# A change to a kernel

A Trainium2 kernel in raw Bass. Each change is traced through the code before it is run; then its result is given, and at the end why.

## The inputs

From the reference program:

~~~python
kernel_name = 'mk_gps_d2_gnn_r16_a771d1'
~~~

The reference program's inputs, by name, type and shape:

~~~text
x: float32 [625, 1024]
src: int32 [20000]
dst: int32 [20000]
edge_type_8: int32 [20000]
L0_gnn_weight: float32 [8, 1024, 1024]
L0_gnn_root: float32 [1024, 1024]
L0_gnn_bias: float32 [1024]
L0_gnn_w_gate: float32 [2048, 1024]
L0_gnn_b_gate: float32 [1024]
L0_mix_Wq: float32 [1024, 1024]
L0_mix_bq: float32 [1024]
L0_mix_Wk: float32 [1024, 1024]
L0_mix_bk: float32 [1024]
L0_mix_Wv: float32 [1024, 1024]
L0_mix_bv: float32 [1024]
L0_mix_Wo: float32 [1024, 1024]
L0_mix_bo: float32 [1024]
L0_ffn_q_nw: float32 [255, 1024]
L0_ffn_q_nb: float32 [255]
L0_ffn_q_w1: float32 [256, 1024, 16]
L0_ffn_q_b1: float32 [256, 16]
L0_ffn_q_w2: float32 [256, 16, 1024]
L0_ffn_q_b2: float32 [256, 1024]
L0_ffn_k_nw: float32 [255, 1024]
L0_ffn_k_nb: float32 [255]
L0_ffn_k_w1: float32 [256, 1024, 16]
L0_ffn_k_b1: float32 [256, 16]
L0_ffn_k_w2: float32 [256, 16, 1024]
L0_ffn_k_b2: float32 [256, 1024]
L0_ffn_v_nw: float32 [255, 1024]
L0_ffn_v_nb: float32 [255]
L0_ffn_v_w1: float32 [256, 1024, 16]
L0_ffn_v_b1: float32 [256, 16]
L0_ffn_v_w2: float32 [256, 16, 1024]
L0_ffn_v_b2: float32 [256, 1024]
L0_ffn_f_nw: float32 [255, 1024]
L0_ffn_f_nb: float32 [255]
L0_ffn_f_w1: float32 [256, 1024, 16]
L0_ffn_f_b1: float32 [256, 16]
L0_ffn_f_w2: float32 [256, 16, 1024]
L0_ffn_f_b2: float32 [256, 1024]
L1_gnn_W: float32 [1024, 1024]
L1_gnn_b: float32 [1024]
L1_mix_Wq: float32 [1024, 1024]
L1_mix_bq: float32 [1024]
L1_mix_Wk: float32 [1024, 1024]
L1_mix_bk: float32 [1024]
L1_mix_Wv: float32 [1024, 1024]
L1_mix_bv: float32 [1024]
L1_mix_Wo: float32 [1024, 1024]
L1_mix_bo: float32 [1024]
L1_ffn_index_b: int32 [128]
L1_ffn_index_t: int32 [128]
L1_ffn_sw1: float32 [512, 1024]
L1_ffn_sb1: float32 [512]
L1_ffn_sw2: float32 [512, 1024]
L1_ffn_sb2: float32 [512]
L1_ffn_sw3: float32 [1024, 512]
L1_ffn_sb3: float32 [1024]
L1_ffn_s_ln_g: float32 [512]
L1_ffn_s_ln_b: float32 [512]
L1_ffn_sg_w: float32 [1, 1024]
L1_ffn_sg_b: float32 [1]
L1_ffn_eg_w: float32 [8, 1024]
L1_ffn_eg_b: float32 [8]
L1_ffn_exp_bias: float32 [8]
L1_ffn_ew1: float32 [8, 512, 1024]
L1_ffn_eb1: float32 [8, 512]
L1_ffn_ew2: float32 [8, 512, 1024]
L1_ffn_eb2: float32 [8, 512]
L1_ffn_ew3: float32 [8, 1024, 512]
L1_ffn_eb3: float32 [8, 1024]
L1_ffn_sel_ln_g: float32 [512]
L1_ffn_sel_ln_b: float32 [512]
~~~

## The kernel

This version passes the check below. Parts that the changes do not touch are left out, as marked.

~~~python
from contextlib import ExitStack
import concourse.bass as bass
from concourse import mybir
F32 = mybir.dt.float32
F32R = mybir.dt.float32r
F16 = mybir.dt.float16
I32 = mybir.dt.int32
U32 = mybir.dt.uint32
ALU = mybir.AluOpType
ACT = mybir.ActivationFunctionType
AX = mybir.AxisListType
N = 625
NT = 5
TP = 628
TH = 314
D = 1024
KD = 8
NE = 20000
EJ = 160
# ... lines 20 to 25 stand in the diff
    for t in ts:
        if t is None:
            continue
        if isinstance(t, list):
            yield from flat(t)
        else:
            yield t
class Lane:
    def __init__(self, sem, soft=False):
        self.sem, self.n, self.steps, self.passed, self.soft = sem, 0, [], {}, soft
    def wait(self, *tickets):
        for sem, v in flat(tickets):
            k = id(sem)
            if self.passed.get(k, 0) < v:
                self.passed[k] = v
                self.steps.append(lambda e, s=sem, v=v: e.wait_ge(s, v))
    def do(self, fn, *tickets):
        self.wait(*tickets)
        self.n += 1
        self.steps.append(lambda e: fn(e).then_inc(self.sem, 1))
        return (self.sem, self.n)
    def quiet(self, fn, *tickets):
        self.wait(*tickets)
        self.steps.append(fn)
    def dma(self, slot, out, in_, *tickets):
        before, sem, ticket = slot.next(self)
        self.wait(before, *tickets)
        self.steps.append(lambda e: e.dma_start(out, in_).then_inc(sem, 16))
        return ticket
    def rows(self, slot, pair, few, *tickets):
        before, sem, ticket = slot.next(self)
# ... lines 57 to 68 left out
        self.steps.append((lambda e: fit(e, (32, 48, 64))) if few else lambda e: start(e, None))
# ... lines 70 to 73 left out
    def scatter(self, slot, dst, idx, src, last, *tickets, few=None):
        return self.rows(slot, lambda r: (dst, bass.IndirectOffsetOnAxis(idx[:r], 0), src[:r], None, last), few,
                         *tickets)
    def run(self, e):
        for s in self.steps:
            s(e)
class Chain:
# ... lines 81 to 89 left out
    def queue(self):
        for lane in self.lanes:
            lane.wait(self.ready)
            lane.steps.append(lambda e, lane=lane: self.run(e, lane))
    def run(self, e, lane):
        v = self.value[id(lane)] = e.value_load(self.flag, min_val=0, max_val=1)
        with e.If(v > 0):
# ... lines 97 to 99 left out
            for times, steps in self.parts:
                ns, nd = len(steps), sum(d for _, _, d in steps)
                if times == 1:
                    self.steps(e, lane, steps, base, 16 * dmas, 0)
                else:
                    with e.Fori(0, times) as i:
                        self.steps(e, lane, steps, i * ns + base, i * (16 * nd) + 16 * dmas, i)
# ... lines 107 to 110 left out
    def steps(self, e, lane, steps, base, dmas, i):
        d = 0
        for k, (l, fn, is_dma) in enumerate(steps):
# ... lines 114 to 122 left out
class Region:
    def __init__(self, nc, ctx, name, words):
        with nc.sbuf_tensor(name, [128, words], F32) as f:
            pass
# ... lines 127 to 129 left out
class Carve:
    def __init__(self, mem, start, end):
        self.mem, self.at, self.end = mem, start, end
    def both(self, words):
        at = slice(self.at, self.at + words)
        self.at += words
        assert self.at <= self.end
        return self.mem.f[:, at], self.mem.r[:, at]
    def __call__(self, words, dt=F32):
        f, r = self.both(words)
        return r if dt is F32R else f if dt is F32 else f.bitcast(dt)
# ... lines 141 to 149 left out
        before = (c.sem, c.n) if c.n else None
# ... lines 151 to 169 left out
def tt(L, out, a, b, op, *w):
    return L.do(lambda e: e.tensor_tensor(out, a, b, op), *w)
def ts(L, out, a, s1, op0, *w, s2=None, op1=None):
    if op1 is None:
        return L.do(lambda e: e.tensor_scalar(out, a, s1, None, op0=op0), *w)
    return L.do(lambda e: e.tensor_scalar(out, a, s1, s2, op0=op0, op1=op1), *w)
def stt(L, out, a, s, b, op0, op1, *w):
    return L.do(lambda e: e.scalar_tensor_tensor(out, a, s, b, op0=op0, op1=op1), *w)
def cpy(L, out, a, *w):
    return L.do(lambda e: e.tensor_copy(out, a), *w)
# ... lines 180 to 183 left out
def red(L, out, a, op, *w):
    return L.do(lambda e: e.tensor_reduce(out, a, axis=AX.X, op=op), *w)
# ... lines 186 to 199 left out
class Kernel:
    def __init__(self, nc, ctx, I, out, upto):
        self.nc, self.ctx, self.I, self.out, self.upto = nc, ctx, I, out, upto
        sem = lambda n: ctx.enter_context(nc.semaphore(n))
        self.V, self.A, self.T, self.P, self.S = [Lane(sem("count_" + n), n == "gpsimd") for n in
                                                  ("vector", "scalar", "tensor", "gpsimd", "sync")]
        self.sem = sem
        self.lanes = [self.V, self.A, self.T, self.P, self.S]
# ... lines 208 to 212 left out
        self.X = sb("X", 10048)
        self.Y = sb("Y", 10240)
        self.G = sb("G", 14336)
        self.C = sb("C", 2200)
        self.ps = ctx.enter_context(nc.psum_tensor("ps", [128, 8, 512], F32))
# ... lines 218 to 229 left out
    def const(self, words, dt=F32):
        c = Carve(self.C, self.cpos, 2200)
# ... lines 232 to 234 left out
    def mark(self, name):
        pass
# ... lines 237 to 240 left out
    def lend(self, raws, *free):
        self.lent += raws
        self.spare += [(x, list(free), self.slot()) for x in raws]
# ... lines 244 to 248 left out
    def load(self):
# ... lines 250 to 263 left out
        self.inload.append((s, raw, slot, self.S.dma(slot, raw, self.chunks[i], free), spare))
        return True
    def split(self):
# ... lines 267 to 277 left out
        v = [tt(self.V, lo[:, :n], raw[:, :n], hi[:, :n], ALU.subtract, a)]
        if self.share:
            v.append(tt(self.P, lo[:, n:], raw[:, n:], hi[:, n:], ALU.subtract, a))
        self.inring.append((hi, lo, v, s))
        if any(raw is x for x in self.lent):
            self.spare.append((raw, v, slot))
        return True
    def prep(self, n):
        while self.load():
            pass
# ... lines 288 to 292 left out
    def consts(self):
        V, P = self.V, self.P
        m = Carve(self.G, 6880, 8192)
        it, row, col, s0 = m(128, I32), m(640, I32), m(1, I32), self.Y[:16, 0:1024].bitcast(I32)
        self.ident = self.const(128)
        self.tri = self.const(64, F16)
        self.ones16 = self.const(64, F16)
        self.iota = self.const(320, F16)
# ... lines 301 to 315 left out
        cpy(P, self.iota, row, q)
        cpy(P, self.iotap, col, r)
# ... lines 318 to 322 left out
        pads = self.pads(self.X, mset(P, self.zero, 0.0))
# ... lines 324 to 326 left out
        ts(P, self.valid, self.tok1, float(N), ALU.is_le, w, pads)
        def rest():
            s1 = P.do(lambda e: e.iota(s0, [[8, 2], [1, 8], [0, 64]], base=0, channel_multiplier=-1), (P.sem, P.n))
            self.ready = ts(P, self.sel[:16, :], s0, 0.0, ALU.is_equal, s1)
        return rest
# ... lines 332 to 339 left out
    def newton(self, r, v, eps, tmp, *w):
        V = self.V
        a = stt(V, tmp, v, eps, r, ALU.add, ALU.mult, *w)
        a = stt(V, tmp, tmp, -0.5, r, ALU.mult, ALU.mult, a)
        return stt(V, r, tmp, 1.5, r, ALU.add, ALU.mult, a)
    def root(self, mv, M, w):
        return act(self.A, mv[:M, 2:3], mv[:M, 1:2], ACT.Sqrt, w, bias=self.eps[:M, :])
    def norm_scale(self, mv, w):
        V = self.V
# ... lines 349 to 351 left out
        return stt(V, q[2], q[0], -1.0, q[3], ALU.mult, ALU.mult, a)
# ... lines 353 to 357 left out
    def split_T(self, src, M, t, hi, lo, *w, banks=(5, 6, 7)):
# ... lines 359 to 361 left out
        for q in range(2):
# ... lines 363 to 369 left out
            c = (slice(None), slice(4 * q, 4 * q + 4), slice(t * 128, t * 128 + M))
            a = acopy(self.A, hi[c], p, pe)
            v = tt(self.V, lo[c], p, hi[c], ALU.subtract, a)
# ... lines 373 to 382 left out
        for _, fn in now:
# ... lines 384 to 442 left out
    def bcast(self, dst, src, slot, *w):
        return self.S.dma(slot, dst, src.partition_broadcast(128), *w)
# ... lines 445 to 448 left out
    def input_tiles(self, XN, S0, st, mvs, rest):
        V, A, P, S, G = self.V, self.A, self.P, self.S, self.G
        xh, xl = self.xk(self.X)
        x = [self.Y[:, 5160 + t * D:5160 + (t + 1) * D] for t in range(4)] + [G[:, 0:D]]
        xn = [G[:, (1 + t) * D:(2 + t) * D] for t in range(NT)]
        ld, nw, self.xw, self.s0w, self.xnw = [], [None] * NT, [None] * NT, [], []
        for t in range(NT):
            ld.append(S.dma(self.slot(), x[t][:ROWS[t], :], self.I["x"][t * 128:t * 128 + ROWS[t], :]))
# ... lines 457 to 472 left out
        def put(t):
            M = ROWS[t]
            r = slice(t * 128, t * 128 + M)
# ... lines 476 to 484 left out
        rest()
# ... lines 486 to 495 left out
    def gnn0(self, xready, S1, S1w, XN, mixdone, post):
        V, A, P, T, S, I = self.V, self.A, self.P, self.T, self.S, self.I
        Y, G = self.Y, self.G
# ... lines 499 to 639 left out
        def evgate(h, t, p, pe):
# ... lines 641 to 646 left out
            L = V if h and t == NT - 1 else P
# ... lines 648 to 669 left out
    def transpose_A(self, Aa, aw, stg):
        V, A, P, T = self.V, self.A, self.P, self.T
# ... lines 672 to 683 left out
        sl = [self.slot() for _ in range(4)]
# ... lines 685 to 705 left out
        V, T = self.V, self.T
# ... lines 707 to 734 left out
    def route(self, dec, dw, R, keep, ml, m, *w, spans=((0, NT),)):
        V, T = self.V, self.T
# ... lines 737 to 741 left out
        rank, top, leaf = m(5), self.const(1), m(5)
# ... lines 743 to 781 left out
        R.update(many=many, manyw=manyw, leaf=leafi.bitcast(U32), liw=liw, leafi=leafi, top=top, topw=topw)
# ... lines 783 to 800 left out
        L = Ls.rearrange("p (g l) -> p g l", g=16)
        Lw = tt(V, L, self.iota[:, 1:257].rearrange("p (g l) -> p g l", g=16),
                lc.unsqueeze(2).to_broadcast([128, 16, 16]), ALU.is_equal, b)
        R.update(idx=idx.bitcast(U32), iw=iw, L=L, Lw=Lw)
        yield
    def leaves(self, trees, rows, rowsw, xg, z, m, mh, mb, gelu, free, bfree, piece, begin=()):
        V, A, P, T, S = self.V, self.A, self.P, self.T, self.S
# ... lines 808 to 827 left out
        def fetch(i):
            R, g = trees[i // 16][1], i % 16
# ... lines 830 to 854 left out
        def first(i):
            j, k, g = i % 2, i // 16, i % 16
            R = trees[k][1]
# ... lines 858 to 892 left out
        def second(i):
            j, g = i % 2, i % 16
            _, R, out, outw = trees[i // 16]
# ... lines 896 to 937 left out
        V = self.V
        top, flag, ready = routes[0]["top"], self.const(1, I32), [R["topw"] for R in routes]
        for R in routes[1:]:
            ready = tt(V, top, top, R["top"], ALU.max, ready)
        return flag, ts(V, flag, top, 128.0, ALU.is_gt, ready)
    def many_tokens(self, trees, flag, ready, rows, gelu, m, m5, m1, *w):
        V, A, P, T = self.V, self.A, self.P, self.T
# ... lines 945 to 953 left out
        I = self.I
        ps = self.ps
# ... lines 956 to 968 left out
        for name, R, out, _ in trees:
# ... lines 970 to 972 left out
        V, A, T, I, ps = self.V, self.A, self.T, self.I, self.ps
# ... lines 974 to 1021 left out
        V, A = self.V, self.A
# ... lines 1023 to 1034 left out
    def prep_rows(self, tree, hi, lo, stg, free, done):
        P, S, T = self.P, self.S, self.T
        name, R, src, srcw = tree
# ... lines 1038 to 1050 left out
    def attention(self, v, kw, qw, XF, xfw, YD, yt, free, unit, X1, x1d, XY, x1y):
        V, A, P, T, S = self.V, self.A, self.P, self.T, self.S
        X, Y, G = self.X, self.Y, self.G
        qh, ql = self.xk(Y)
        kh, kl = self.xk(G)
        name, R, src, srcw = v
# ... lines 1057 to 1066 left out
        for t in range(NT):
            M = ROWS[t]
            d = S.dma(self.slot(), vlf[t][:M, :], src[t * 128:t * 128 + M, :], srcw, free)
            g = P.gather(self.slot(), vhf[t][:M, :], self.I[name + "b2"], R["leaf"][:M, t:t + 1], 255, R["liw"],
# ... lines 1071 to 1075 left out
        def value(t):
            M = ROWS[t]
            b = acopy(A, vh[t][:M, :], vlf[t][:M, :], vd[t])
            vw.append(tt(V, vl[t][:M, :], vlf[t][:M, :], vh[t][:M, :], ALU.subtract, b))
        pw, rw = [None] * NT, [None] * NT
        pfree = [free] * 3
        def scores(t):
# ... lines 1083 to 1085 left out
            c = slice(t * 128, t * 128 + M)
            for k in range(KD):
                for th in range(2):
                    o = self.ps[:M, b0 + th, 0:TH]
                    r = slice(th * TH, th * TH + TH)
                    mm(T, o, qh[:, k, c], kh[:, k, r], k == 0, False)
                    mm(T, o, qh[:, k, c], kl[:, k, r], False, False)
                for th in range(2):
                    r = slice(th * TH, th * TH + TH)
# ... lines 1095 to 1099 left out
            a = red(V, q(0), p0, ALU.max, pe, free)
            b = red(V, q(1), p1, ALU.max)
# ... lines 1102 to 1112 left out
        def flip(t):
            M = ROWS[t]
            c = slice(t * 128, t * 128 + M)
# ... lines 1116 to 1124 left out
            d = tt(V, ql[:, 0:4, c], p, qh[:, 0:4, c], ALU.subtract, a)
            e = tt(V, ql[:113, 4, c], p4, qh[:113, 4, c], ALU.subtract, b)
# ... lines 1127 to 1131 left out
        def values(t):
            M = ROWS[t]
            i = t % 3
            r0 = slice(t * 128, t * 128 + M)
            d = S.dma(self.slot(), yn[i][:M, :], XF[r0, :], xfw, dead[4], yfree[i])
            T.wait(self.bank[4], self.bank[5], vw, ptw[t])
            cs = slice(t * 128, t * 128 + M)
            for c in range(2):
                for j in range(NT):
                    K = ROWS[j]
                    o = self.ps[:M, 4 + c, :]
                    x = slice(c * 512, c * 512 + 512)
# ... lines 1144 to 1147 left out
            a = stt(V, y3, self.ps[:M, 4:6, :], mx[:M, t, 3:4], y3, ALU.mult, ALU.add, pe, d, rw[t])
            self.bank[4] = self.bank[5] = a
            yw[t] = a
            st = self.store(A, self.slot(), YD[r0, :], yn[i][:M, :], a)
            self.ydw.append(st)
        def add(t):
            M = ROWS[t]
            r0 = slice(t * 128, t * 128 + M)
            d = S.dma(self.slot(), xb[:M, :], X1[r0, :], x1d, pfree, self.xyw[-1:])
            b = tt(P, xb[:M, :], xb[:M, :], yn[t % 3][:M, :], ALU.add, yw[t], d)
            self.xyw.append(self.store(P, self.slot(), XY[r0, :], xb[:M, :], b))
# ... lines 1159 to 1189 left out
    def gnn1(self, xready, x2, S2, aw, free, after):
        V, A, P, T, S, I = self.V, self.A, self.P, self.T, self.S, self.I
        G, Y = self.G, self.Y
        xh, xl = self.xk(self.X)
        at = [G.r[:, i * 3140:(i + 1) * 3140].rearrange("p (s c) -> p s c", s=NT) for i in range(2)]
        hh = [Y.r[:, i * 2560:(i + 1) * 2560].rearrange("p (t c) -> p t c", t=NT) for i in range(2)]
# ... lines 1196 to 1204 left out
        def evh(h, t, p, pe):
# ... lines 1206 to 1212 left out
            hw[t] = stt(V, hh[1][:M, t, :], x, dv[:M, t:t + 1], hh[0][:M, t, :], ALU.mult, ALU.subtract, b)
            tfree[i] = hw[t]
            return a
        def aggregate(h):
            nonlocal read
            c = slice(h * 512, (h + 1) * 512)
            for t in range(NT):
# ... lines 1220 to 1223 left out
                for j in range(NT):
                    K = ROWS[j]
                    cs = slice(t * 128, t * 128 + M)
# ... lines 1227 to 1229 left out
                a = stt(V, x2[t][:M, c], o, dv[:M, t:t + 1], x2[t][:M, c], ALU.mult, ALU.add, pe)
# ... lines 1231 to 1239 left out
    def norm512(self, x, M, st, mv, g, b, *w):
        V, A = self.V, self.A
# ... lines 1242 to 1245 left out
        yield
        a = recip(V, q(3), q(2), a)
        a = self.newton(q(3), q(1), 1e-5, q(2), a)
        a = stt(V, q(2), q(0), -1.0, q(3), ALU.mult, ALU.mult, a)
        a = act(A, x, x, ACT.Identity, a, bias=q(2), scale=q(3))
        yield
        a = tt(V, x, x, g, ALU.mult, a)
        yield tt(self.P, x, x, b, ALU.add, a)
    def moe_index(self, m, *w):
        V, P, T, S, I = self.V, self.P, self.T, self.S, self.I
        ii, f = self.const(2, I32), self.const(8)
        eq, lt = m(128), m(128)
        gi, si = self.const(1, I32), self.const(1, I32)
        sl = [self.slot() for _ in range(2)]
        d = [S.dma(sl[0], ii[:, 0:1], I["ib"], *w), S.dma(sl[1], ii[:, 1:2], I["it"], *w)]
        q = lambda i: f[:, i:i + 1]
        a = cpy(V, f[:, 0:2], ii, d, (V.sem, V.n))
# ... lines 1263 to 1266 left out
        c = stt(V, q(1), q(3), float(N), q(1), ALU.mult, ALU.add, c)
        d = ts(V, q(3), q(1), 0.0, ALU.is_ge, c)
        d = tt(V, q(2), q(2), q(3), ALU.mult, d)
        d = ts(V, q(3), q(1), float(N) - 1, ALU.is_le, d)
        d = tt(V, q(2), q(2), q(3), ALU.mult, d)
        e = ts(V, q(4), q(1), 0.0, ALU.max, d, s2=float(N) - 1, op1=ALU.min)
        g = cpy(V, gi, q(4), e)
        g6 = ts(V, q(6), q(2), -100000.0, ALU.mult, g, s2=100000.0, op1=ALU.add)
        g7 = tt(V, q(7), q(6), q(1), ALU.add, g6)
        yield
        T.wait(g7, self.bank[7])
        pe = tr(T, self.ps[:, 7, 0:128], q(7).to_broadcast([128, 128]), self.ident, report=True)
# ... lines 1279 to 1282 left out
        k = red(V, q(5), eq, ALU.max, k)
# ... lines 1284 to 1286 left out
        self.moe = gi.bitcast(U32), g, si.bitcast(U32), k
        yield
    def ffn1(self, x3, xw, X3, x3d, XN3, xn3d, out, free):
        V, A, P, T, S, I = self.V, self.A, self.P, self.T, self.S, self.I
        xh, xl = self.xk(self.X)
        SO = self.dram("SO", [N, D])
        m = Carve(self.Y, 0, 10240)
# ... lines 1294 to 1301 left out
        ti = m(1, I32)
        f = m(8)
        mv, st = [m(4) for _ in range(3)], [m(6) for _ in range(3)]
        m2 = Carve(self.G, 5120, 14336)
# ... lines 1306 to 1313 left out
        lent = [self.Y[:, at + i * 2048:at + (i + 1) * 2048] for i in range(2)] + [self.G[:, m2.at - 2048:m2.at]]
# ... lines 1315 to 1318 left out
        gwd = S.dma(self.slot(), gwf, I["f1gw"], free)
# ... lines 1320 to 1325 left out
        def gates():
# ... lines 1327 to 1336 left out
            c = red(V, q(0), oh, ALU.max, b)
            c = ts(V, oh, oh, q(0), ALU.is_lt, c, s2=100.0, op1=ALU.mult)
            c = tt(V, oh, oh, i8, ALU.add, c)
            c = red(V, q(0), oh, ALU.min, c)
            sel["ti"] = cpy(V, ti, q(0), c)
# ... lines 1342 to 1344 left out
            c = red(V, q(1), es, ALU.add, c)
# ... lines 1346 to 1359 left out
        def ev2(h, t, p, pe):
# ... lines 1361 to 1370 left out
            def flip():
# ... lines 1372 to 1377 left out
                cs = slice(t * 128, t * 128 + M)
                d = acopy(A, sth[:, :, cs], pp, pe, free)
                self.bank[7] = tt(V, stl[:, :, cs], pp, sth[:, :, cs], ALU.subtract, d)
# ... lines 1381 to 1388 left out
        def ev3(h, t, p, pe):
# ... lines 1390 to 1393 left out
            c = slice(h * 512, (h + 1) * 512)
            r = slice(t * 128, t * 128 + M)
# ... lines 1396 to 1398 left out
            sfree[i] = self.store(S, soft[i], SO[r, c], sog[i][:M, :], a)
            sfree[j] = self.store(S, soft[j], out[r, c], sog[j][:M, :], b)
# ... lines 1401 to 1405 left out
        def expert(e, which, acc):
            b = 5 + self.turn % 2
            self.turn += 1
            for g in range(2):
                wh, wl, v, s = self.pop()
                T.wait(v, self.bank[b], sel["xm"])
                for kk in range(4):
                    k = g * 4 + kk
                    n = slice(kk * 512, (kk + 1) * 512)
# ... lines 1415 to 1421 left out
            else:
                mw[which] = stt(V, acc, self.ps[:, b, :], oh[:, e:e + 1], acc, ALU.mult, ALU.add, pe, mw[which])
            self.bank[b] = mw[which]
        def after(g, t):
            if (g, t) == (1, 0):
                f3 = gwf.rearrange("p (k n) -> p k n", k=KD)
                a = acopy(A, gw[:, :, 0, :], f3, gwd)
                sel["gw"] = tt(V, gw[:, :, 1, :], f3, gw[:, :, 0, :], ALU.subtract, a)
# ... lines 1430 to 1443 left out
        sl = [self.slot() for _ in range(5)]
        tiu = ti.bitcast(U32)
        g1 = P.gather(sl[0], osel[:, 0:512], I["eb1"], tiu, 7, sel["ti"], sel["xmread"])
        g2 = P.gather(sl[1], osel[:, 512:1024], I["eb2"], tiu, 7, sel["ti"], sel["xmread"])
# ... lines 1448 to 1451 left out
        self.lend([self.X[:, i * 2048:(i + 1) * 2048] for i in range(4)], xdead)
# ... lines 1453 to 1466 left out
        zw = list(self.norm512(h1, 128, st[2], mv[2], eg, eb, a, bw["eg"], bw["eb"]))
        def flip():
# ... lines 1469 to 1474 left out
            sel["z"] = self.bank[7] = tt(V, zt[1], pp, zt[0], ALU.subtract, d)
# ... lines 1476 to 1481 left out
        tail = Carve(self.Y, 0, 7584)
        e3, sr, xr = tail(D), tail(D), tail(D)
        dead = (T.sem, T.n)
        ge = P.gather(sl[2], e3, I["eb3"], tiu, 7, dead)
        ow = [b, b]
        for e in range(8):
            if e == 2:
                gs_ = P.gather(sl[3], sr, SO, gi, N - 1, sod, dead)
                gx_ = P.gather(sl[4], xr, X3, gi, N - 1, x3d, dead)
            if e == 4:
                a = stt(V, xr, sr, q(3), xr, ALU.mult, ALU.add, gs_, gx_, sel["w"])
                a = stt(V, xr, e3, q(4), xr, ALU.mult, ALU.add, ge, a)
                ohw = ts(V, oh, oh, q(4), ALU.mult, a)
                ow = [stt(V, xr[:, c * 512:(c + 1) * 512], osel[:, c * 512:(c + 1) * 512], q(4),
                          xr[:, c * 512:(c + 1) * 512], ALU.mult, ALU.add, ow[c]) for c in range(2)]
            for c in range(2):
# ... lines 1498 to 1500 left out
                for k in range(4):
                    n = slice(k * 512, (k + 1) * 512)
# ... lines 1503 to 1509 left out
                else:
                    ow[c] = stt(V, acc, self.ps[:, bk, :], oh[:, e:e + 1], acc, ALU.mult, ALU.add, pe, ow[c],
                                ohw if e > 3 else None)
                self.bank[bk] = ow[c]
        self.stores.append(P.scatter(sl[0], out, si, xr, N - 1, ow, siw, outd))
    def load_edges(self, *w):
        S, I = self.S, self.I
        m = Carve(self.G, 6400, 8192)
        e = [m(EJ, I32) for _ in range(3)]
        sl = [self.slot() for _ in range(3)]
        self.edges = e
        self.edgew = [S.dma(sl[i], e[i], I[n], *w) for i, n in enumerate(("src", "dst", "typ"))]
        self.word = self.const(EJ, I32)
        self.addr = self.Y[:, 10048:10048 + EJ].bitcast(I32)
        self.b5 = self.const(EJ, I32)
        self.most = self.const(2)
        self.flagC = self.const(1, I32)
    def rank_edges(self):
        V, P, T, S = self.V, self.P, self.T, self.S
        G = self.G
        src, dst, typ = self.edges
        word, addr, b5 = self.word, self.addr, self.b5
        O = G[:, 0:3200].bitcast(F16)
        L = G[:, 3200:6400].bitcast(F16)
        m = Carve(G, 6880, 8128)
        sh, bi = m(EJ, I32), m(EJ, I32)
        bf, up, wt = [m(EJ // 2, F16) for _ in range(3)]
        B16 = m(320, F16)
        T16 = m(40, F16)
        T32 = m(80)
        self.SORT = self.dram("SORT", [128 * NCH, 1], I32)
        fill = self.G[:, 3200:3400].bitcast(I32)
        f = mset(P, fill, 1023 * 128, self.ready, self.rfreeY)
        sf = self.slot()
        fw = P.dma(sf, self.SORT.rearrange("(p c) o -> p (c o)", p=128), fill, f)
        a = ts(V, word, dst, 7, ALU.logical_shift_left, self.edgew)
        b = ts(V, sh, src, 127, ALU.bitwise_and)
        c = tt(V, word, word, sh, ALU.bitwise_or, a, b)
        a = ts(V, bi, src, 7, ALU.logical_shift_right)
        b = stt(V, bi, bi, 8.0, typ, ALU.mult, ALU.add, a)
        c = cpy(V, bf, bi, b)
        d = ts(V, b5, bi, 5.0, ALU.mult)
        d = ts(V, up, dst, float(DL), ALU.is_ge, self.edgew)
        d = ts(V, wt, up, 15.0, ALU.mult, d, s2=1.0, op1=ALU.add)
        yield
        O3 = O.rearrange("p (j b) -> p j b", b=40)
        for j in range(0, EJ, 32):
            o = tt(V, O3[:, j:j + 32, :], bf[:, j:j + 32].unsqueeze(2).to_broadcast([128, 32, 40]),
                   self.iota[:, 0:40].unsqueeze(1).to_broadcast([128, 32, 40]), ALU.is_equal, c, self.ready,
                   self.rfreeY)
            yield
        O4 = O.rearrange("p (J i b) -> p J i b", i=10, b=40)
        L4 = L.rearrange("p (J i b) -> p J i b", i=10, b=40)
        B3 = B16.rearrange("p (J b) -> p J b", b=40)
        w3 = wt.rearrange("p (J i) -> p J i", i=10)
        a = mset(V, L4[:, :, 0, :], 0.0, fw)
        for i in range(1, 11):
            x = L4[:, :, i, :] if i < 10 else B3
            b = tt(V, x, O4[:, :, i - 1, :], w3[:, :, i - 1:i].to_broadcast([128, 16, 40]), ALU.mult, o, d)
# ... lines 1569 to 1580 stand in the diff
            return stt(V, lower, upper, -16.0, x, ALU.mult, ALU.add, b)
        a = parts(C3[:, 0], C3[:, 1], B3, a, self.rfreeY)
# ... lines 1583 to 1588 stand in the diff
        a = ts(V, P2[:, :, 0, :], self.ps[:, 7, 0:80].rearrange("p (h b) -> p h b", h=2), 1000.0, ALU.min, pe)
        z = red(V, self.most, self.ps[:, 7, 80:160].rearrange("p (h b) -> p h b", h=2), ALU.max)
        self.bank[7] = [a, z]
        z = ts(V, self.most[:, 1:2], self.most[:, 1:2], float(CAP[0] - CAP[1]), ALU.add, z)
        z = tt(V, self.most[:, 0:1], self.most[:, 0:1], self.most[:, 1:2], ALU.max, z)
        self.mostw = ts(V, self.flagC, self.most[:, 0:1], float(CAP[0]), ALU.is_gt, z)
        for J in range(15):
# ... lines 1596 to 1642 stand in the diff
        so = [m(64, F16) for _ in range(6)]
        w = Carve(self.G, m.at, m.at + NCH)(NCH, I32)
        wi = Carve(self.G, m.at + NCH, m.at + 2 * NCH)(NCH, I32)
        do = [m(TP // 2, F16) for _ in range(6)]
        t = P.dma(self.slot(), w, self.SORT.rearrange("(p c) o -> p (c o)", p=128), self.scattered, *free)
        yield
        a = ts(V, wi, w, 127, ALU.bitwise_and, t, *free)
        b = cpy(V, ws, wi, a)
        a = ts(V, wi, w, 7, ALU.logical_shift_right, b)
        b = cpy(V, wd, wi, a)
        ofree = [b] * 6
        hot = {}
        self.cfree = [list(free), list(free)]
        self.Cw = [[None] * NT for _ in range(8)]
        def hots(k):
            r, s = k // NT, k % NT
            hot[k] = []
            for c in range(5):
                i = (5 * k + c) % 6
                col = (s * 8 + r) * 5 + c
                ts(V, so[i], self.iota[:, 0:128], ws[:, col:col + 1], ALU.is_equal, ofree[i])
                d = slice(0, DL) if c < 3 else slice(DL, TP)
                hot[k].append(ts(V, do[i][:, d], self.iota[:, d], wd[:, col:col + 1], ALU.is_equal))
        hots(0)
        yield
        for k in range(8 * NT):
            r, s = k // NT, k % NT
            T.wait(self.bank[6], self.bank[7])
            for c in range(5):
                i = (5 * k + c) % 6
                T.wait(hot[k][c])
                d, o = (slice(0, DL), self.ps[:, 6, 0:DL]) if c < 3 else (slice(DL, TP), self.ps[:, 7, 0:TP - DL])
# ... lines 1675 to 1680 left out
            yield
    def many_edges(self, *w):
        V, A, P, T = self.V, self.A, self.P, self.T
        m = Carve(self.G, 0, 8192)
        wi, bt = m(EJ, I32), m(EJ, I32)
        ws, wd, bf, me = m(EJ), m(EJ), m(EJ), m(EJ)
        cur = m(1)
        so, do = m(64, F16), m(TP // 2, F16)
        ct = m(TP)
        word, b5 = self.word, self.b5
# ... lines 1691 to 1695 left out
        bits(wi, word, 127, ALU.bitwise_and)
        copy(ws, wi)
        bits(wi, word, 7, ALU.logical_shift_right)
        copy(wd, wi)
        ch.step(V, lambda e, i: e.tensor_scalar(bf, b5, 0.2, 0.25, op0=ALU.mult, op1=ALU.add))
        ch.step(V, lambda e, i: e.tensor_scalar(bf, bf, -0.25, None, op0=ALU.add))
        copy(wi, bf)
        bits(bt, wi, 7, ALU.bitwise_and)
        copy(bf, bt)
        bits(wi, wi, 3, ALU.logical_shift_right)
# ... lines 1706 to 1709 left out
        for j in range(EC):
# ... lines 1711 to 1713 left out
            def mul(e, i, j=j):
                e.matmul(self.ps[:, 5, 0:TH], so, do[:, 0:TH], start=j == 0, stop=j == EC - 1)
                return e.matmul(self.ps[:, 6, 0:TH], so, do[:, TH:TP], start=j == 0, stop=j == EC - 1)
# ... lines 1717 to 1724 left out
    def pads(self, base, *w):
        v = base.r[:, 0:2 * KD * TP].rearrange("p (a b) -> p a b", b=TP)[:, :, N:TP]
        return cpy(self.P, v, self.zero.unsqueeze(2).to_broadcast([128, 2 * KD, TP - N]), *w)
    def mix(self, name, sin, sinw, sout, layer, xready, yfree, mfree, piece, keepx=None, post=None, feed=None):
        nc, V, A, T, S = self.nc, self.V, self.A, self.T, self.S
        I = self.I
        piece = piece or (lambda: None)
        xh, xl = self.xk(self.X)
        Y, G = self.Y, self.G
        m = Carve(G, 8128, 14336)
# ... lines 1735 to 1743 left out
        Kt = Y[:, 0:2560].rearrange("p (t c) -> p t c", t=5)
        Vt = Y[:, 2560:2560 + 2600].rearrange("p (t j c) -> p t j c", t=5, j=4)
        sl = self.slot()
        slq = self.slot()
        tq0 = S.dma(slq, bqc, I[name + "bq"], mfree)
# ... lines 1749 to 1755 left out
        for h in range(2):
            kw, vw = [None] * 5, [None] * 5
            bk = self.bcast(bc[:, 0:512], I[name + "bk"][0:1, h * 512:(h + 1) * 512], sl, bfree)
            def evk(h, t, p, pe):
# ... lines 1760 to 1765 left out
                kw[t] = stt(V, Kt[:M, t, :], a, 0.0, b, ALU.max, ALU.add, z, kread, yfree)
# ... lines 1767 to 1772 left out
            bv = self.bcast(bc[:, 512:1024], I[name + "bv"][0:1, h * 512:(h + 1) * 512], sl, bfree)
# ... lines 1774 to 1787 left out
            for jj in range(4):
# ... lines 1789 to 1796 left out
                for q in range(2):
                    r = slice(q * 64, q * 64 + 64)
                    a = cpy(V, kvb[r, j, r], self.ps[r, bb, r], pe, z1)
                    c = 8 + (j % 4) * 2 + q
                    b = cpy(V, ks[r, j, c:c + 1], self.ps[r, bb, 128:129], z1)
# ... lines 1802 to 1805 left out
        oh, ol = self.xk(self.Y)
        of = self.Y[:, KD * TP:2 * KD * TP].rearrange("p (k t) -> p k t", k=KD)
# ... lines 1808 to 1815 left out
        def attend(j, th):
# ... lines 1817 to 1827 left out
            if jj == 3 and th == 1:
# ... lines 1829 to 1832 left out
                nw[g] = tt(V, rnl, rn, rnh, ALU.subtract, c)
        def scale(j, th):
# ... lines 1835 to 1845 left out
            ow[j][th] = tt(V, ol[:, j, th * TH:(th + 1) * TH], o, oh[:, j, th * TH:(th + 1) * TH], ALU.subtract, b)
        T.wait(self.ready)
        for c4 in range(4):
            hi, lo, v, s = self.pop(0)
            for jj in range(2):
# ... lines 1851 to 1853 left out
                for k in range(KD):
# ... lines 1855 to 1868 left out
                    for th in range(2):
                        sl_ = slice(th * TH, (th + 1) * TH)
# ... lines 1871 to 1873 left out
                    for th in range(2):
                        sl_ = slice(th * TH, (th + 1) * TH)
# ... lines 1876 to 1878 left out
                a = ts(V, tq, p, bqc[:, j:j + 1], ALU.add, pe, tq0, tqfree, s2=0.0, op1=ALU.min)
# ... lines 1880 to 1900 left out
        bo = self.bcast(bc2, I[name + "bo"], sl)
        n = 0
        def evo(h, t, p, pe):
# ... lines 1904 to 1907 left out
            d = S.dma(sls[i], sbuf[i][:M, :], sin[t * 128:t * 128 + M, h * 512:(h + 1) * 512], sfree[i], sinw)
# ... lines 1909 to 1925 left out
def program(nc, ins, out, upto=99):
    ctx = ExitStack()
    with ctx:
        K = Kernel(nc, ctx, ins, out, upto)
        I = ins
# ... lines 1931 to 1958 left out
        K.chunks += [I["ew3"][g] for g in range(16)]
        V, A, T, P, S = K.V, K.A, K.T, K.P, K.S
        rest = K.consts()
        XN = K.dram("XN", [N, D])
        S0 = K.dram("S0", [N, D])
        S1 = K.dram("S1", [N, D])
        xh, xl = K.xk(K.X)
        sts = K.const(24)
        mv8 = K.const(40)
        flip, put = K.input_tiles(XN, S0, sts, mv8[:, 0:20], rest)
        K.load_edges()
        rk = []
        def feed(k, t):
            if k == 3 and t < 3:
                flip(t + 2)
            if k == 0 and t == 0:
                flip(1)
            if k == 3 and t < 3:
                put(t)
            if k == 0 and t == 4:
                put(3)
                put(4)
                K.rfreeY = [K.xnw, K.s0w, (T.sem, T.n)]
                rk.append(K.rank_edges())
            if t == 4:
                next(rk[0])
        xw = K.xw
# ... lines 1986 to 1991 stand in the diff
        x1d, xfd, xfw = [], [], [None] * NT
        mvf = mv8.rearrange("p (f t) -> p f t", f=8)
        stf = [K.G[:, 10064 + 12 * t:10076 + 12 * t] for t in range(NT)]
        got = {}
        def scale(*tiles):
            a = K.ffn_scale(mvf[:, :, tiles[0]:tiles[-1] + 1], [got[t][2] for t in tiles])
            def apply():
                for t in tiles:
                    x1, xf, _ = got[t]
                    M = ROWS[t]
                    b = act(A, xf[:M, :], x1[:M, :], ACT.Identity, a, bias=mvf[:M, 2, t:t + 1],
                            scale=mvf[:M, 3, t:t + 1])
                    xfd.append(K.store(P, K.slot(), XF[t * 128:t * 128 + M, :], xf[:M, :], b))
                    K.defer(4 if t < 2 else 4 + (t > 2), lambda t=t, xf=xf, b=b: flip(t, xf, b))
            def flip(t, xf, b):
                xfw[t] = K.split_T(xf, ROWS[t], t, xh, xl, b, K.xdead)
            if tiles[0]:
                K.defer(3, apply)
            else:
                apply()
        def post(t, h, x1, xf, w):
            M = ROWS[t]
            if h == 0:
                if t == 0:
                    mset(V, mvf[:, 0:2, :], 1.0)
                K.half_stats(x1, M, stf[t], 0, w, K.ATw)
                return
            x1d.append(K.store(S, K.slot(), X1[t * 128:t * 128 + M, :], x1[:M, :], w))
# ... lines 2020 to 2030 left out
        mt, mk = Carve(K.G, 0, 10048), Carve(K.G, 10048, 14336)
        R = {n: {} for n in "qkvf"}
        nb = Carve(K.G, 13312, 14336)
# ... lines 2034 to 2038 left out
        route = {"q": K.route(*dec["q"][:2], R["q"], mk, mt, mt)}
# ... lines 2040 to 2043 left out
        raws = [K.Y[:, i * 2048:(i + 1) * 2048] for i in range(4)]
        lent += raws
        K.lend(raws, free)
        begin = [K.Y[:, 8192 + i * D:9216 + i * D] for i in range(2)]
# ... lines 2048 to 2053 left out
        trees = [("f" + n, R[n], Q[n], []) for n in "qkv"]
        qw, kw, yt = [], [], [None] * NT
        kh, kl = K.xk(K.G)
        stg = [K.X[:, 9024:10048], K.G[:, 13312:14336]]
        prep = {}
        def pieces(i):
            if i in (0, 6):
                n = "kv"[i // 6]
                m = Carve(K.G, at, 5952)
                route[n] = K.route(*dec[n][:2], R[n], mk, m, m, now())
            if i < 12:
                next(route["kv"[i // 6]], None)
            if i == 12:
                K.recall(lent)
                prep["many"] = K.too_many([R[n] for n in "qkv"])
            if i == 16:
                assert K.returned(lent)
                K.many_tokens(trees, *prep["many"], XF, False, Carve(K.Y, 0, 10048), Carve(K.G, 0, 5120), Carve(K.G, 5120, 10048),
                              [(L.sem, L.n) for L in K.lanes if L.n], trees[0][3], xfd)
                prep["q"] = K.prep_rows(trees[0], *K.xk(K.Y), stg, now(), qw)
# ... lines 2074 to 2080 left out
        m = Carve(K.G, 10512, 13312)
        mx = Carve(K.X, 0, 9024)
        xg = [mx(D) for _ in range(2)]
        z += [acopy(A, x, K.zero.to_broadcast([128, D]), free) for x in xg]
        K.leaves(trees, XF, xfd, xg, z, mx, m, m, False, free, bfree, pieces, begin)
        free = now()
        ff = K.decide("ff", kh, kl, yt, K.X[:, 9216:9472], Carve(K.G, 12976, 14336), free)
        def unit():
            next(ff[2])
            if len(ff[1]) == 2:
                route["f"] = K.route(*ff[:2], R["f"], Carve(K.G, 11072, 11216), Carve(K.G, 11216, 11932),
                                     Carve(K.Y, 4164, 5024), now(), spans=((0, 2), (2, 4), (4, NT)))
            if len(ff[1]) in (2, 4):
                next(route["f"])
        x2 = [K.Y[:, 5120 + t * D:5120 + (t + 1) * D] for t in range(NT)]
        x1w = [None] * NT
        def x1y(t):
            x1w[t] = S.dma(K.slot(), x2[t][:ROWS[t], :], XY[t * 128:t * 128 + ROWS[t], :], K.xyw[t], now(), K.ydw)
        K.attention(trees[2], kw, qw, XF, xfd, YD, yt, free, unit, X1, x1d, XY, x1y)
        tree = ("ff", R["f"], Q["f"], [])
        xn2 = [K.Y[:, t * D:(t + 1) * D] for t in range(NT)]
        free = now() + K.ydw + K.xyw
        atw, x2b = [], [None] * NT
        mx = Carve(K.X, 0, 9024)
        xg = [mx(D) for _ in range(2)] + [K.X[:, 9024:10048]]
        z = [acopy(A, x, K.zero.to_broadcast([128, D]), free) for x in xg]
        for _ in route["f"]:
            pass
        many = K.too_many([R["f"]])
        ax, y4 = [None] * NT, []
        flent = [K.G[:, i * 2048:(i + 1) * 2048] for i in range(4)]
        def early(i):
# ... lines 2113 to 2117 left out
            if i == 1:
                for x, src in ((x2[4], X1), (xn2[4], YD)):
                    y4.append(S.dma(K.slot(), x[:ROWS[4], :], src[512:N, :], free))
# ... lines 2121 to 2123 left out
            if step == 0 and 0 <= t < NT:
                M = ROWS[t]
                ax[t] = P.gather(K.slot(), xn2[t][:M, :], I["ffb2"], R["f"]["leaf"][:M, t:t + 1], 255, R["f"]["liw"],
# ... lines 2127 to 2131 left out
        K.leaves([tree], YD, K.ydw, xg, z, mx, Carve(K.G, 10048, 11072), Carve(K.G, 11216, 12976), True, free, free, early)
        assert K.returned(flent)
        K.prep(2)
        K.many_tokens([tree], *many, YD, True, Carve(K.X, 0, 10048), Carve(K.Y, 0, 5120), Carve(K.G, 6280, 10048),
# ... lines 2136 to 2139 left out
        fd = [S.dma(sx[t], xn2[t][:ROWS[t], :], Q["f"][t * 128:t * 128 + ROWS[t], :], tree[3], x2b[t])
              for t in range(NT)]
        zx = K.pads(K.X, free)
# ... lines 2143 to 2169 left out
        def post(t, w):
            M = ROWS[t]
            i = t % 2
            if t == 0:
                K.zx = K.pads(K.X, K.xkdone)
# ... lines 2175 to 2183 left out
        mi = K.moe_index(Carve(K.G, 7304, 8128), mfree)
        x3w = K.mix("m1", SX, gd, None, 1, x2t, gd, mfree, lambda: next(mi, None), keepx=x3, post=post)
        free = now()
        K.ffn1(x3, x3t, X3, x3d, XN3, xn3d, out, free)
        S.wait(K.stores)
        with nc.Block() as block:
            block.sync(S.run)
# ... lines 2191 to 2194 left out
def layout(i):
# ... lines 2196 to 2202 left out
    def edges(e, pad):
        return np.concatenate([e, np.full(128 * EJ - NE, pad, e.dtype)]).reshape(EJ, 128).T
# ... lines 2205 to 2258 left out
~~~

## The check

Each version is built for the chip and then run in the instruction-level simulator with its race detector on. The run must end, and the outputs must be finite and agree with the reference within bounds. A version can fail by a data race, a semaphore race, a deadlock, NaN or inf, wrong values, a read of memory that it has not written, or a refusal by the build. The simulator fills memory that was never written with NaN and refuses most reads of bytes that still belong to an earlier tile. The race detector takes semaphore waits and drains, with what follows from them, as order. Queue order serves between TensorE's matmuls and transposes, except in the row-tile case below; on another engine it does not order a compute instruction's write after an earlier compute instruction's read, whatever the distance. It also counts as data races, when nothing orders them, two engines on one PSUM bank and 32-partition quadrant, reads included; two matmuls from different row tiles of one tiling mode into one bank and quadrant; and two Pool instructions in which different Q7 cores both read or both write the same 16 partitions, the cores being counted from each operand's start partition. A wait on an engine's compute instruction covers its earlier compute instructions. Most reads of SBUF or PSUM bytes last written under another tensor's name are refused, padding included.

## Change 1, to the kernel above

~~~diff
--- before.py
+++ after.py
@@ -20,6 +20,7 @@
 EC = 157
 DL = 240
 CAP = 384, 256
+SP = 0, 3, 3, 0
 NCH = 200
 ROWS = [128, 128, 128, 128, 113]
 def flat(ts):
@@ -1569,12 +1570,14 @@
             a = tt(V, x, x, L4[:, :, i - 1, :], ALU.add, a, b)
             if i % 2 == 0:
                 yield
-        m = Carve(self.Y, 5160, 10048)
+        m = Carve(self.Y, 8320, 10048)
         C3 = m(640, F16).rearrange("p (h J b) -> p h J b", h=2, b=40)
         P2 = m(640, F16).rearrange("p (h J b) -> p h J b", h=2, b=40)
+        rank, rest = [m(EJ), m(EJ)], m(40)
+        m = Carve(self.X, 8320, 10048)
         R, half = m(800, F16), [m(400, F16), m(200, F16), m(100, F16)]
-        rank = [m(EJ) for _ in range(4)]
-        ri, r7 = m(EJ, I32), m(EJ, I32)
+        rank.append(m(EJ))
+        ri, r7 = sh, bi
         def parts(lower, upper, x, *w):
             b = ts(V, upper, x, 0.0625, ALU.mult, *w, s2=1536 - 0.46875, op1=ALU.add)
             b = ts(V, upper, upper, -1536.0, ALU.add, b)
@@ -1583,6 +1586,20 @@
         a = red(V, T32.rearrange("p (h b) -> p h b", h=2), C3.rearrange("p h J b -> p h b J"), ALU.add, a)
         a = cpy(V, T16, T32, a)
         yield
+        R4 = R.rearrange("p (J i b) -> p J i b", i=10, b=40)
+        Rs = [x.rearrange("p (c b) -> p c b", c=40) for x in (R, *half)]
+        def extract(q, k, *w):
+            J = slice(4 * q, 4 * q + 4)
+            x = L4[:, J, :, :] if k == 0 else P2[:, k - 1, J, :].unsqueeze(2).to_broadcast([128, 4, 10, 40])
+            e = tt(V, R4, x, O4[:, J, :, :], ALU.mult, *w)
+            for i in range(3):
+                n = 20 >> i
+                e = tt(V, Rs[i + 1], Rs[i][:, :, 0:n], Rs[i][:, :, n:2 * n], ALU.add, e)
+            return red(V, rank[k][:, 40 * q:40 * q + 40], Rs[3], ALU.add, e)
+        e = None
+        for q in range(2):
+            e = extract(q, 0, e, a)
+            yield
         T.wait(a, self.bank[7])
         mm(T, self.ps[:, 7, 0:80], self.tri, T16, True, True)
         pe = mm(T, self.ps[:, 7, 80:160], self.ones16, T16, True, True, report=True)
@@ -1596,47 +1613,42 @@
             a = tt(V, P2[:, :, J + 1, :], P2[:, :, J, :], C3[:, :, J, :], ALU.add, a)
             if J % 5 == 4:
                 yield
-        R4 = R.rearrange("p (J i b) -> p J i b", i=10, b=40)
-        Rs = [x.rearrange("p (c b) -> p c b", c=40) for x in (R, *half)]
-        e = None
-        for q in range(4):
-            J = slice(4 * q, 4 * q + 4)
-            for k in range(3):
-                x = L4[:, J, :, :] if k == 0 else P2[:, k - 1, J, :].unsqueeze(2).to_broadcast([128, 4, 10, 40])
-                e = tt(V, R4, x, O4[:, J, :, :], ALU.mult, a, e)
-                for i in range(3):
-                    n = 20 >> i
-                    e = tt(V, Rs[i + 1], Rs[i][:, :, 0:n], Rs[i][:, :, n:2 * n], ALU.add, e)
-                e = red(V, rank[k][:, 40 * q:40 * q + 40], Rs[3], ALU.add, e)
-                yield
-        r, lower, upper, x = rank
-        b = ts(V, x, r, 0.0625, ALU.mult, e, s2=-0.46875, op1=ALU.add)
-        b = cpy(V, ri, x, b)
-        b = cpy(V, x, ri, b)
-        c = stt(V, r, x, -16.0, r, ALU.mult, ALU.add, b)
-        c = tt(V, lower, lower, r, ALU.add, c)
-        b = tt(V, upper, upper, x, ALU.add, b)
-        b = tt(V, upper, upper, lower, ALU.subtract, b, c)
-        b = tt(V, upper, upper, up, ALU.mult, b)
-        b = tt(V, r, lower, upper, ALU.add, b)
-        yield
-        a = cpy(V, ri, r, b)
-        b = ts(V, r7, ri, 127, ALU.bitwise_and, a)
-        c = ts(V, ri, ri, 7, ALU.logical_shift_right, b)
-        b = stt(V, addr, r7, float(NCH), b5, ALU.mult, ALU.add, b)
-        c = tt(V, addr, addr, ri, ALU.add, c, b)
-        c = stt(V, addr, up, float(CAP[0] // 128), addr, ALU.mult, ALU.add, c)
-        d = stt(V, r, up, float(CAP[0] - CAP[1]), r, ALU.mult, ALU.add, a)
-        d = ts(V, r7, r, float(CAP[0]), ALU.is_ge, d, b, s2=100000.0, op1=ALU.mult)
-        d = tt(V, addr, addr, r7, ALU.add, c, d)
         sl = [self.slot() for _ in range(6)]
         self.share = 0
         P.wait(fw)
-        for j in range(EC):
-            P.scatter(sl[j % 6], self.SORT, addr[:, j:j + 1].bitcast(U32), word[:, j:j + 1], 128 * NCH - 1, d)
+        for q in range(4):
+            for k in range(q < 2, 3):
+                e = extract(q, k, a, e)
+                yield
+            J = slice(40 * q, 40 * q + 40)
+            r, lower, upper, x = [y[:, J] for y in rank] + [rest]
+            rq, r7q, upq, aq = ri[:, J], r7[:, J], up[:, J], addr[:, J]
+            b = ts(V, x, r, 0.0625, ALU.mult, e, s2=-0.46875, op1=ALU.add)
+            b = cpy(V, rq, x, b)
+            b = cpy(V, x, rq, b)
+            c = stt(V, r, x, -16.0, r, ALU.mult, ALU.add, b)
+            c = tt(V, lower, lower, r, ALU.add, c)
+            b = tt(V, upper, upper, x, ALU.add, b)
+            b = tt(V, upper, upper, lower, ALU.subtract, b, c)
+            b = tt(V, upper, upper, upq, ALU.mult, b)
+            b = tt(V, r, lower, upper, ALU.add, b)
+            f = cpy(V, rq, r, b)
+            b = ts(V, r7q, rq, 127, ALU.bitwise_and, f)
+            c = ts(V, rq, rq, 7, ALU.logical_shift_right, b)
+            b = stt(V, aq, r7q, float(NCH), b5[:, J], ALU.mult, ALU.add, b)
+            c = tt(V, aq, aq, rq, ALU.add, c, b)
+            c = stt(V, aq, upq, float(CAP[0] // 128), aq, ALU.mult, ALU.add, c)
+            d = stt(V, r, upq, float(CAP[0] - CAP[1]), r, ALU.mult, ALU.add, f)
+            d = ts(V, r7q, r, float(CAP[0]), ALU.is_ge, d, b, s2=100000.0, op1=ALU.mult)
+            d = tt(V, aq, aq, r7q, ALU.add, c, d)
+            for j in range(40 * q, min(40 * q + 40, EC)):
+                P.scatter(sl[j % 6], self.SORT, addr[:, j:j + 1].bitcast(U32), word[:, j:j + 1], 128 * NCH - 1, d)
+            for _ in range(SP[q]):
+                yield
         self.scattered = [x.ticket() for x in sl]
-        self.ranked = [d, o, a]
+        self.ranked = [d, o, f]
         yield
+        print("rank steps done")
     def build_C(self, cb, m, *free):
         V, A, P, T = self.V, self.A, self.P, self.T
         ws, wd = m(NCH), m(NCH)
@@ -1986,6 +1998,7 @@
         sw = K.mix("m0", S0, K.s0w, S1, 0, xw, [K.ready], [K.ready], lambda: next(rk[0], None), feed=feed)
         for _ in rk[0]:
             pass
+        print('mix done', [(x, K.S.n) for x in ()])
         mixdone = [sw, (T.sem, T.n), (V.sem, V.n), (A.sem, A.n)]
         X1, XF, YD, XY = [K.dram(n, [N, D]) for n in ("X1", "XF", "YD", "XY")]
         Q = {n: K.dram("F" + n, [N, D]) for n in "qkvf"}
~~~

### Trace

1. The hunks, in order.
   - A constant `SP = 0, 3, 3, 0` is added.
   - In `rank_edges`, the Y carve moves from 5160 to 8320. C3, P2, two rank arrays and `rest` stay in Y. `R`, `half` and the third rank array move to `self.X`, 8320 to 10048. `ri, r7` become `sh, bi`.
   - `extract` is defined, and its k=0 part for q=0 and 1 runs before the prefix matmuls into bank 7.
   - The index arithmetic and the scatters are split into four groups of 40 columns, with `SP[q]` yields after each.
   - `self.ranked` takes `f` in place of `a`. Two prints are added.

2. `SP` is read only in `for _ in range(SP[q])`, q = 0..3. `NE`, `TP` and the other constants are untouched, and no printed line binds another global `SP`. Closed.

3. Space. In Y: C3 640 + P2 640 + two ranks 320 + `rest` 40 = 1640 words, so 8320 to 9960, below 10048; `addr` starts at 10048. In X: R 800 + 400 + 200 + 100 + rank 160 = 1660, so 8320 to 9980, below 10048. The assert in `Carve.both` passes here. Dtypes are unchanged: `m(800, F16)` is 800 words, or 1600 halves, matching 4*10*40 in `R4`.

4. Does `ri, r7 = sh, bi` destroy live data? `sh` is last read by `c = tt(V, word, word, sh, ...)`. `bi` is last read by `cpy(V, bf, bi, b)` and `ts(V, b5, bi, 5.0, ...)`. The first new write to `ri` is `cpy(V, rq, x, b)`, whose `b` is a late V ticket. A wait on it covers all earlier V instructions, including those readers. `up`, `wt` and `bf` are separate carves. Closed by that ticket.

5. The per-group arithmetic. For q=0, J=0:40: `extract(0,1)` and `extract(0,2)` run (k from `True` = 1), because k=0 ran early. For q=2, k runs 0, 1, 2. `rank[0][:, 0:80]` therefore comes from the early part and 80:160 from the late part. `r, lower, upper, x = [y[:, J] for y in rank] + [rest]` gives four names, and `rest` is [128, 40], the width of J. Each chain starts with `e`, which covers the last group's use of `x`. Does reordering k=0 before the prefix matter? For k=0, `L4[:, J]` and `O4[:, J]` are read, both finished before `a`. P2 is needed only for k=1 and 2, after `a` of the J loop. Values agree.

6. Scatter. For q=3, `range(120, min(160, 157))` covers 120..156, so all 157 columns are issued once. The DMA reads `addr[:, j:j+1]` of group q while V writes another group's columns, so the bytes are disjoint. `d` covers each group's `aq`. P is ordered after the fill by `P.wait(fw)`. Could P block V? Every ticket waited on belongs to an instruction queued earlier in program order, so no cycle forms.

7. Who else uses X[8320:10048]? `self.xk(self.X)` gives xh and xl, and `pads` views `base.r[:, 0:2 * KD * TP]`, which is 2*8*628 = 10048 words as 16 rows of 628. Word 8320 lies in row 13 (8164..8792). Rows 13, 14 and 15 are the low parts for k = 5, 6 and 7. `split_T` fills such `lo` rows by `tt(V, lo[c], p, hi[c], ALU.subtract, a)`. The new R, `half` and third rank array therefore lie over xl for k = 5..7.

8. Is xl still needed when R is first written? `mix` m0 takes `xh, xl = self.xk(self.X)` and projects K and V for h in 0, 1, then Q in `for c4 in range(4)`. The generator is created in `feed` at `k == 0 and t == 4`, with `next(rk[0])` there and further steps from `piece`. Yields before the first extract: 1 after the setup, 5 from the `range(0, EJ, 32)` loop, 5 from the even i, and 1 after T16, so 12. The first write to R comes in the thirteenth step, and the next one after it. The matmul operand lines of `mix` are left out. The hi/lo split written for every tile has no other use in this phase, and the printed scheme in `scores` multiplies `qh` by `kl` explicitly.

9. Could the thirteenth step fall after the last Q matmul? The code before the change kept R, C3 and the ranks at Y 5160..8900 for all its steps. `of = Y[:, KD * TP:2 * KD * TP]` covers 5024..10048 and is written in attend and scale. The printed waits of the rank chain do not refer to those writes. For that version to be free of races, the rank steps have to lie before the first outputs in the Q loop, so its thirteenth step of about 29 lies before the Q projection is finished. The new order puts the R write at about the same place. It is thus before X is dead, while T still reads X for the rest of K, V and Q.

10. Does a wait order it? The write is `e = tt(V, R4, x, O4[:, J, :, :], ALU.mult, *w)` with w = (None, a). `a` is a V ticket chained from the C3 reduction, and its only T ticket is `self.rfreeY`, taken at `(T.sem, T.n)` when the rank began. Later T matmuls are covered only where V has happened to wait, directly or through other waits, for something at or after them. In the other direction, T gains an order after V only through bank releases, and the release for a rotating bank is an older V ticket. A T matmul issued ahead reads xl while V writes R, with no ticket between them. The Trainium skill's overview says engines run in parallel and synchronise only through semaphores, so nothing else orders the two. Where a wait happens to cover the pair, the low parts would still be overwritten.

11. Y 8320 in the stretched tail: `SP` adds six yields, so the later groups run later in `mix`. Rows j = 5..7 of `ol` and `of` overlap 8320..9960. If steps reach that part of the Q loop, the same kind of unordered access appears. The call counts are left out, so this remains possible only.

12. The prints touch no machine state. `self.ranked = [d, o, f]` keeps a ticket at least as late as before.

13. Weighing: the arithmetic, scatter and aliasing of `sh`/`bi` close. The X scratch over live xl rows does not: no printed wait ties it to T's reads, and no free ticket for X was added. An unordered V write against T reads is the first expected failure. The doubt is the unprinted schedule of `mix`, which could put these steps after X is dead.

Verdict before the run: it fails with a data race (chance of passing: 30 in 100).

### Result

The version failed with a data race.

~~~text
RaceCondition: Single-core race (core 0)
WRITE(X) without proper synchronization with prior op READ(X_r) which is PE instruction #369, but this WRITE is only synchronized with PE instructions through #300.
Prior Instruction I-16197 :  PE Matmult out=[dt.float32@ps_set:[[4096, 128], [1, 512]]] in=[dt.float32r@ring_r_set+5120:[[16384, 128], [1, 512]], dt.float32r@X_r_set+8792:[[10048, 128], [1, 128]]] start_tensor_calc=False stop_tensor_calc=False tile_size=(128, 128) tile_position=(0, 0) 
Current Instruction I-1700 : DVE TensorTensor wait:S[count_vector]>=129 out=[dt.float16@X_set+16640:[[20096, 128], [1, 1600]]] in=[dt.float16@G_set+6400:[[28672, 128], [1, 1600]], dt.float16@G_set:[[28672, 128], [1, 1600]]] op=AluOpType.mult  update:S[count_vector]++1
~~~

## Trying a fix

Steps 7, 8 and 10 found it. `X_r` offset 8792 is xl row k = 6, read by PE instruction #369; the DVE write of 1600 halves at `X_set+16640`, word 8320, is `R` in `extract(0, 0)`, ordered only through PE #300. A repair must take all this scratch out of live X, including `half` and the third rank.

~~~diff
--- before.py
+++ after.py
@@ -1574,8 +1574,5 @@
         C3 = m(640, F16).rearrange("p (h J b) -> p h J b", h=2, b=40)
         P2 = m(640, F16).rearrange("p (h J b) -> p h J b", h=2, b=40)
-        rank, rest = [m(EJ), m(EJ)], m(40)
-        m = Carve(self.X, 8320, 10048)
-        R, half = m(800, F16), [m(400, F16), m(200, F16), m(100, F16)]
-        rank.append(m(EJ))
+        rank, rest = [m(EJ), m(EJ), Carve(G, 7440, 7600)(EJ)], m(40)
         ri, r7 = sh, bi
         def parts(lower, upper, x, *w):
@@ -1587,14 +1584,13 @@
         a = cpy(V, T16, T32, a)
         yield
-        R4 = R.rearrange("p (J i b) -> p J i b", i=10, b=40)
-        Rs = [x.rearrange("p (c b) -> p c b", c=40) for x in (R, *half)]
         def extract(q, k, *w):
+            Rq = L[:, 1600 * q:1600 * q + 1600].rearrange("p (c b) -> p c b", c=40)
             J = slice(4 * q, 4 * q + 4)
             x = L4[:, J, :, :] if k == 0 else P2[:, k - 1, J, :].unsqueeze(2).to_broadcast([128, 4, 10, 40])
-            e = tt(V, R4, x, O4[:, J, :, :], ALU.mult, *w)
+            e = tt(V, L4[:, J, :, :], x, O4[:, J, :, :], ALU.mult, *w)
             for i in range(3):
                 n = 20 >> i
-                e = tt(V, Rs[i + 1], Rs[i][:, :, 0:n], Rs[i][:, :, n:2 * n], ALU.add, e)
-            return red(V, rank[k][:, 40 * q:40 * q + 40], Rs[3], ALU.add, e)
+                e = tt(V, Rq[:, :, 0:n], Rq[:, :, 0:n], Rq[:, :, n:2 * n], ALU.add, e)
+            return red(V, rank[k][:, 40 * q:40 * q + 40], Rq[:, :, 0:5], ALU.add, e)
         e = None
         for q in range(2):
~~~

Nothing in `rank_edges` touches X now. Each quarter of `L` is 1600 halves, read for k = 0 once and then its own scratch; the halving adds work in place under chained tickets. The third rank takes `B16`'s first 160 words, G 7440 to 7600, dead after `parts` and covered by `a`. The printed scheme keeps the values. The main doubt is step 11: late groups may still use Y 8320 to 9960 while attention outputs reach those rows. Chance of passing: 72 in 100.

The patched version passed the check.

The run confirms that moving `R`, `half` and the third rank out of X cures the fault; the patched version was not run on a chip. No wait was added. It gives up the X placement and the separate fold buffers: each quarter of `L` is overwritten by its own extraction, and the third rank depends on the fixed words 7440 to 7600. The late groups' use of Y 8320 to 9960, the forecast's main doubt, raised no fault in this check.

## Why change 1 failed

The rule is that a write over another engine's matmul operand must be ordered after the last read that needs the old bytes, by a semaphore wait that covers that read directly or through other waits. The Trainium skill's big-picture page says that engines run in parallel and are ordered only by semaphores, so a chip can read corrupted operands too (not run). Before the change this scratch lay in Y from 5160, away from the operand X, and its first steps waited on `self.rfreeY` for the earlier users of Y.

The trace in hindsight. Step 7, and step 10 where it finds no ticket on T's later reads, decided it and hold: row 13 spans 8164 to 8792, so `R`, which ends at 9120, reaches row 14, and no printed ticket ties the write to T's later reads. The counts hold: 12 yields before the first extract, about 29 steps in the old version, Y ending at 9960, X at 9980.

Steps 8 to 10 rested on left-out lines of `mix`, on an inference from the old version's freedom from races, and on a guess about bank releases. The result settles that a PE read of X is not ordered before the write. Step 10 is false where it says that T gains an order after V only through bank releases: `T.wait(a, self.bank[7])` in `rank_edges` also waits on the V ticket `a`. That ticket is older than the writes to `R`, so it orders nothing here.

Step 11's second suspicion did not come true in the check: the patched version keeps `SP`, C3, P2, two ranks and `rest` in Y 8320 to 9960, and it passed. Which printed or left-out order protects them there is not shown.

To carry over. When scratch moves into a buffer that another engine still reads as a matmul operand, convert its offset to the rows it covers, and find the wait that puts the write after the last read that needs those rows. A wait on the writer's own chain supplies that order only if the writer's engine has itself waited, directly or through other waits, for something at or after that read.
